# A change to a kernel

A Trainium2 kernel in raw Bass. Each change is traced through the code before it is run; then its result is given, and at the end why.

## The inputs

From the reference program:

~~~python
kernel_name = 'mk_vit_tower_postln_d1_tok_img256_r4_4946d8'
~~~

The reference program's inputs, by name, type and shape:

~~~text
x: float32 [32, 64, 64, 1]
L0_tok_p_w: float32 [3, 32]
L0_tok_p_b: float32 [32]
L0_tok_fw1: float32 [4, 32, 32, 12, 12, 2]
L0_tok_fw2: float32 [4, 32, 32, 12, 12, 2]
L0_tok_w_w: float32 [4, 32, 32]
L0_tok_w_b: float32 [4, 32]
L0_tok_bn_g: float32 [4, 32]
L0_tok_bn_b: float32 [4, 32]
L0_tok_q_w: float32 [32, 1]
L0_tok_q_b: float32 [1]
L0_attn_Wq: float32 [4, 64, 64]
L0_attn_Wk: float32 [4, 64, 64]
L0_attn_Wv: float32 [4, 64, 64]
L0_attn_Wo: float32 [4, 64, 64]
L0_attn_bo: float32 [4, 64]
L0_attn_ln1_g: float32 [4, 64]
L0_attn_ln1_b: float32 [4, 64]
L0_attn_W1: float32 [4, 64, 256]
L0_attn_b1: float32 [4, 256]
L0_attn_W2: float32 [4, 256, 64]
L0_attn_b2: float32 [4, 64]
L0_attn_ln2_g: float32 [4, 64]
L0_attn_ln2_b: float32 [4, 64]
L0_ffn_sW1: float32 [64, 64]
L0_ffn_sb1: float32 [64]
L0_ffn_sW2: float32 [64, 128]
L0_ffn_sb2: float32 [128]
L0_ffn_sW3: float32 [128, 64]
L0_ffn_sb3: float32 [64]
L0_ffn_eW1: float32 [4, 64, 128]
L0_ffn_eb1: float32 [4, 128]
L0_ffn_eW2: float32 [4, 128, 64]
L0_ffn_eb2: float32 [4, 64]
L0_ffn_eW3: float32 [4, 64, 64]
L0_ffn_eb3: float32 [4, 64]
L0_ffn_gW: float32 [64, 4]
L0_ffn_gb: float32 [4]
~~~

## The kernel

This version passes the check below. Parts that the changes do not touch are left out, as marked.

~~~python
import itertools
import numpy as np
import concourse.bass as bass
from concourse import mybir
from contextlib import ExitStack
LAYERS = 4
BATCH = 32
S = 64
CH = 32
MODES = 12
Q = 32
P = 128
# ... lines 13 to 61 left out
        for par in range(2):
# ... lines 63 to 91 left out
        both = np.einsum("jk,m->jkm", wave_x @ fx, wave_y @ fy)
# ... lines 93 to 108 left out
        pair, par = ky // 2, ky % 2
# ... lines 110 to 121 left out
        for part in range(4):
# ... lines 123 to 159 left out
def tower_kernel(nc, pixels, turned, weights, lift_rows, modes, table, grid, grid_spectra, tower_out):
# ... lines 161 to 166 left out
    KYP = MODES // 2
# ... lines 168 to 172 left out
    with ExitStack() as ctx:
        def sb(name, shape):
            return ctx.enter_context(nc.sbuf_tensor(name, shape, f32))
        def sem(name):
            return ctx.enter_context(nc.semaphore(name))
# ... lines 178 to 189 left out
        ps = ctx.enter_context(nc.psum_tensor("ps", [P, 4096], f32))
# ... lines 191 to 206 left out
        G = [A[:, 2048 * i:2048 * (i + 1)] for i in range(4)]
# ... lines 208 to 222 left out
        def bank(i, n=1):
            return ps[:, 512 * i:512 * (i + n)]
# ... lines 225 to 280 left out
        s_out = sem("s_out")
# ... lines 282 to 286 left out
        def _(sp):
# ... lines 288 to 317 left out
            sp.dma_start(kept_table, grid[:, GRID_ALL + L_TURNED:]).then_inc(s_out, 16)
            sp.wait_ge(s_out, 16)
# ... lines 320 to 322 left out
        def _(pool):
            def negate(l, ky):
                pool.wait_ge(s_rload[ky], 16 * (l + 1))
                nc.gpsimd.tensor_scalar(W[ky][:, :, 0:CH], W[ky][:, :, 0:CH], sign, 0.0, ALU.mult, ALU.add).then_inc(s_rky, 1)
# ... lines 327 to 331 left out
        def _(act):
            act.wait_ge(s_lift, 3)
            nc.scalar.copy(l_spec, bank(1)[:, 0:MODES * PAIRS]).then_inc(s_lspec, 1)
            scale, bias = small[:, 0:1], small[:, 1:2]
            for l in range(L):
                def relu(n):
                    pair = Vk[:, :, P * n:P * (n + 1)]
                    nc.scalar.activation(pair, pair, ACT.Relu, bias=bias, scale=scale).then_inc(s_relu, 1)
# ... lines 340 to 353 left out
                if l == L - 1:
# ... lines 355 to 369 left out
                    nc.scalar.activation(small[:, 10:11], small[:, 9:10], ACT.Sqrt).then_inc(s_sqrt, 1)
                    act.wait_ge(s_one, 1)
                    nc.scalar.copy(z_one[:, 0:384], bank(0)[:, 0:384]).then_inc(s_onea, 1)
                    act.wait_ge(s_oney, 1)
                    nc.scalar.copy(g_one[:, 0:512], bank(2)).then_inc(s_ga, 1)
                    act.wait_ge(s_pbias, 1)
                    act.wait_ge(s_u0, 1)
                    nc.scalar.activation(u_out[:, 0:512], bank(4), ACT.Identity, bias=small[:, 14:15], scale=1.0).then_inc(s_ua, 1)
                    break
                for q in range(OCT):
                    for r in range(4):
                        for h in range(2):
                            act.wait_ge(s_U, 2 * (UNITS * l + 4 * q + r) + h + 1)
                            nc.scalar.activation(Vm[:, 2 * h:2 * h + 2, r, 512 * q:512 * (q + 1)],
                                                 bank(half_of_u(q, r) + 2 * h, 2).rearrange("p (m n) -> p m n", m=2),
                                                 ACT.Identity, bias=w_bias[l]).then_inc(s_V, 1)
                act.wait_ge(s_bn, 3 * l + 3)
                nc.scalar.activation(small[:, 10:11], small[:, 9:10], ACT.Sqrt).then_inc(s_sqrt, 1)
        @block.vector
        def _(dve):
            chain = [0]
            def link(ins):
                chain[0] += 1
                ins.then_inc(s_chain, 1)
                dve.wait_ge(s_chain, chain[0])
            nc.vector.memset(ps[:, :], 0.0).then_inc(s_zero, 1)
# ... lines 396 to 408 left out
            def lifted(k):
# ... lines 410 to 412 left out
                for ky in range(2 * k, 2 * k + 2):
                    view = MZ[:, 512 * ky:512 * (ky + 1)].rearrange("p (i s) -> p i s", s=Q)
                    fixed = l_fixed[:, Q * ky:Q * (ky + 1)].unsqueeze(1).broadcast_to([P, PAIRS, Q])
                    nc.vector.scalar_tensor_tensor(out=view, in0=view, scalar=lift_col[:, 0:1], in1=fixed,
                                                   op0=ALU.mult, op1=ALU.add).then_inc(s_min, 1)
            for l in range(L):
# ... lines 419 to 450 left out
                if l == L - 1:
# ... lines 452 to 455 left out
                    for k in range(KYP):
# ... lines 457 to 467 left out
                        if k == 0:
# ... lines 469 to 473 left out
                            nc.vector.reduce_sum(tally[:, C_MEAN + 1:C_MEAN + 2], MZ[:, 0:32], mybir.AxisListType.X).then_inc(s_Z, 1)
# ... lines 475 to 480 left out
                    nc.vector.reduce_sum(small[:, 3:4], weighed[:, C_MEAN:C_ALL], mybir.AxisListType.X).then_inc(s_bn, 2)
# ... lines 482 to 490 left out
                    nc.vector.tensor_tensor(small[:, 15:16], small[:, 0:1], q_gain, ALU.mult).then_inc(s_p, 1)
                    dve.wait_ge(s_p, 1)
                    nc.vector.tensor_scalar(m_spectra, last_t[:, L_SPECTRA:L_SPECTRA + 48], small[:, 15:16], None,
                                            ALU.mult).then_inc(s_masks, 1)
                    dve.wait_ge(s_wp, 1)
                    link(nc.vector.tensor_copy(small[:, 17:18], bank(7)[:, 0:1]))
                    nc.vector.tensor_scalar(m_pixels, last_t[:, L_PIXELS:L_PIXELS + 256], small[:, 17:18], None,
                                            ALU.mult).then_inc(s_masks, 1)
                    link(nc.vector.tensor_tensor(small[:, 12:13], small[:, 0:1], small[:, 6:7], ALU.mult))
                    link(nc.vector.tensor_tensor(small[:, 12:13], bn_bias[l], small[:, 12:13], ALU.add))
                    nc.vector.tensor_tensor(small[:, 16:17], small[:, 12:13], q_gain, ALU.mult).then_inc(s_p, 1)
# ... lines 502 to 549 left out
                nc.vector.tensor_tensor(small[:, 4:5], small[:, 7:8], small[:, 7:8], ALU.mult).then_inc(s_bn, 1)
# ... lines 551 to 555 left out
                nc.vector.scalar_tensor_tensor(out=small[:, 1:2], in0=small[:, 0:1], scalar=small[:, 5:6], in1=bn_bias[l],
                                               op0=ALU.mult, op1=ALU.add).then_inc(s_norm, 1)
                dve.wait_ge(s_norm, l + 1)
        @block.tensor
        def _(pe):
            pe.wait_ge(s_zero, 1)
            pe.wait_ge(s_const, 96)
            nc.tensor.matmul(bank(2)[:, 0:P].rearrange("p (b c) -> p b c", b=4), lift,
                             conv_w[0].unsqueeze(1).broadcast_to([P, 4, CH]), start=True, stop=True).then_inc(s_lift, 1)
# ... lines 565 to 574 left out
            for l in range(L):
                layout = l % 2
                def forward_y(u):
# ... lines 578 to 580 left out
                    for yh in range(2):
                        for j in range(4):
                            for i in range(4):
                                rows = slice(Q * i, Q * (i + 1))
                                last = nc.tensor.matmul(bank(i)[Q * j:Q * (j + 1), :].rearrange("p (s k c) -> p s k c", s=2, k=8),
                                                        fwd_y[rows, Q * yh:Q * (yh + 1)],
                                                        T3[rows, j // 2, yh, slots, 8 * (j % 2):8 * (j % 2) + 8, :],
                                                        start=yh == 0, stop=yh == 1, tile_position=(Q * i, Q * j))
# ... lines 589 to 598 left out
                def convolve(m):
# ... lines 600 to 602 left out
                    for j in range(4):
                        for ii in range(2):
                            rows = slice(Q * (2 * (m % 2) + ii), Q * (2 * (m % 2) + ii + 1))
                            last = nc.tensor.matmul(bank(6 + ii)[Q * j:Q * (j + 1), :].rearrange("p (k n) -> p k n", k=4), conv_w[l][rows, :],
                                                    Vk[rows, 4 * j:4 * (j + 1), P * n:P * (n + 1)], start=True, stop=True,
                                                    tile_position=(rows.start, Q * j))
# ... lines 609 to 636 left out
                def grid_of(quad):
                    at = 512 * half_of_x(quad) + P * KYP
                    nc.tensor.matmul(ps[:, at:at + P], lift_w[0:64, :], grid_x[0:64, :], start=True, stop=True, tile_position=(0, 0))
                def inverse_x(quad, ks):
                    base = half_of_x(quad)
                    for k in ks:
                        for par in range(2):
                            rows = slice(64 * par, 64 * (par + 1))
                            at = 512 * (base + 2 * par) + P * k
                            last = nc.tensor.matmul(ps[:, at:at + P], MZ[rows, 1024 * k + P * quad:1024 * k + P * (quad + 1)],
                                                    inv_x[layout][rows, :], start=True, stop=True, tile_position=(64 * par, 0))
# ... lines 648 to 652 left out
                for k in range(KYP):
# ... lines 654 to 661 left out
                    for kx in range(MODES):
                        for par in range(2):
                            for kxh in range(2):
                                rows = slice(64 * kxh, 64 * (kxh + 1))
# ... lines 666 to 668 left out
                                last = nc.tensor.matmul(out.rearrange("p (i b) -> p i b", b=2),
                                                        W[ky][rows, kx, :], src, start=True, stop=True, tile_position=(64 * kxh, 64 * par))
# ... lines 671 to 673 left out
                    if l == L - 1:
# ... lines 675 to 677 left out
                        for par in range(2):
                            for kxh in range(2):
                                for ri in range(2):
                                    rows = slice(Q * (2 * kxh + ri), Q * (2 * kxh + ri + 1))
                                    at = Q * (2 * par + ri)
                                    ky = 2 * k + par
                                    src = MZ[rows, 512 * ky:512 * (ky + 1)].rearrange("p (i k b) -> p k i b", i=PAIRS, b=2)[:, 0:MODES]
                                    last = nc.tensor.matmul(bank(4 + kxh)[at:at + Q, 0:384].rearrange("p (k i b) -> p k i b", i=PAIRS, b=2),
                                                            conv_w[l][rows, :], src, start=True, stop=True, tile_position=(rows.start, at))
# ... lines 687 to 689 left out
                def unit(q, r):
                    base = half_of_u(q, r)
                    kernel, depth, back = (conv_w[l], Q, inv_y) if l else (lift_w[:, 0:CH], 1, grid_y)
                    def inverse_y(step):
                        for quad in range(2):
                            for h in range(2):
                                rows = slice(64 * h, 64 * (h + 1))
                                i = ((0, 2, 1, 3), (1, 3, 0, 2))[h][step]
                                x = Q * (16 * i + 4 * r)
                                at = 512 * (base + i) + 256 * quad + P * h
                                last = nc.tensor.matmul(ps[:, at:at + P], G[(2 * q + quad) % 4][rows, x:x + P], back[rows, :],
                                                        start=False, stop=step >= 2 and quad == 1, tile_position=(64 * h, 0))
                        return last
                    done = 2 * (UNITS * l + 4 * q + r)
                    for j in range(4):
                        for i in range(4):
                            rows = slice(Q * i, Q * i + depth)
                            nc.tensor.matmul(bank(base + i)[Q * j:Q * (j + 1), :], kernel[rows, :],
                                             Vm[rows, j, r, 512 * q:512 * (q + 1)], start=True, stop=False,
                                             tile_position=(Q * i, Q * j))
# ... lines 710 to 750 left out
            def warm(n):
                for _ in range(n):
                    nc.tensor.matmul(bank(7), first, tab[:, 0:512], start=True, stop=True)
            pe.wait_ge(s_square, 2 * PAIRS)
            warm(3)
            pe.wait_ge(s_bn, 3 * (L - 1) + 2)
            nc.tensor.matmul(bank(6)[:, 0:2], average, small[:, 2:4], start=True, stop=True).then_inc(s_join, 1)
            warm(3)
            pe.wait_ge(s_p, 1)
            nc.tensor.matmul(bank(7)[:, 0:1], last_t[0:Q, L_TURNED:], small[0:Q, 15:16], start=True, stop=True,
                             tile_position=(0, 0)).then_inc(s_wp, 1)
            pe.wait_ge(s_masks, 1)
            for k in range(KYP):
                for kxh in range(2):
                    at = Q * (k % 4)
                    last = nc.tensor.matmul(bank(kxh)[at:at + 8, 0:384], m_spectra[:, 8 * k:8 * (k + 1)],
                                            MZ[:, 1024 * k + 384 * kxh:1024 * k + 384 * (kxh + 1)],
                                            start=k < 4, stop=k >= 4 or k in (2, 3), tile_position=(0, at))
            last.then_inc(s_one, 1)
            def pixels_of(h, ks):
                for k in ks:
                    for b in range(2):
                        for kh in range(2):
                            at = 64 * b + Q * kh
                            nc.tensor.matmul(bank(4 + h)[at:at + Q, :], m_pixels[:, Q * k:Q * (k + 1)],
                                             Vk[:, 8 * kh + k, 512 * (2 * h + b):512 * (2 * h + b + 1)],
                                             start=k == 0, stop=False, tile_position=(0, at))
# ... lines 778 to 784 left out
            for h in range(2):
                for t in range(8):
                    for b in range(2):
                        for ri in range(2):
                            at = 64 * b + Q * ri
                            image = 16 * h + 8 * b + t
                            last = nc.tensor.matmul(bank(2 + h)[at:at + 2 * MODES, S * t:S * (t + 1)],
                                                    z_one[:, image:image + BATCH * (2 * MODES - 1) + 1:BATCH],
                                                    last_t[:, L_Y + S * ri:L_Y + S * (ri + 1)], start=True, stop=True, tile_position=(0, at))
# ... lines 794 to 802 left out
DEPTH = 4
EMB = 64
HEADS = 8
DH = EMB // HEADS
FF = 4 * EMB
TILES = BATCH * S // P
GROUPS = 4
GT = TILES // GROUPS
GP = GT // 2
GH = GT * HEADS
GW = GT * EMB
VW = P + 2
# ... lines 815 to 817 left out
NATURAL = 3 * P + 2 + EXPERTS
W_LN, W_B1, W_BO, W_LAYER = 896, 900, 902, 904
E_1, E_2, E_3, E_S1, E_S2, E_S3 = 0, 512, 768, 896, 1024, 1152
E_G, E_B1, E_B2, E_SB1, E_SB2, E_GB, E_B3, E_SB3, E_ALL = 1216, 1224, 1228, 1230, 1231, 1232, 1236, 1748, 1749
def token_layout(Wq, Wk, Wv, Wo, bo, ln1_g, ln1_b, W1, b1, W2, b2, ln2_g, ln2_b):
    out = np.zeros((DEPTH, P, W_LAYER), np.float32)
    for l in range(DEPTH):
        for par in range(2):
            rows = slice(EMB * par, EMB * (par + 1))
# ... lines 827 to 832 left out
            out[l, rows, W_BO] = bo[l]
            out[l, rows, W_BO + 1] = b2[l]
# ... lines 835 to 840 left out
def mixture_layout(sW1, sb1, sW2, sb2, sW3, sb3, eW1, eb1, eW2, eb2, eW3, eb3, gW, gb):
    out = np.zeros((P, E_ALL), np.float32)
    for par in range(2):
        rows = slice(EMB * par, EMB * (par + 1))
# ... lines 845 to 853 left out
            out[rows, E_B2 + ep] = eb2[2 * ep + par]
    for e in range(EXPERTS):
        out[:, E_2 + EMB * e:E_2 + EMB * (e + 1)] = eW2[e]
        out[:, E_B1 + e] = eb1[e]
        for t in range(TILES):
            at = E_B3 + EMB * (t % 8)
            out[EXPERTS * t + e, at:at + EMB] = eb3[e]
    out[:, E_S3:E_S3 + EMB] = sW3
    out[:, E_SB2] = sb2
# ... lines 863 to 869 stand in the diff
    for b, kh, i, k in itertools.product(range(2), range(2), range(4), range(8)):
        natural[b, kh, i, k, b, i, kh, k] = 1.0
    return np.concatenate([np.eye(P), own, np.eye(P) - np.kron(np.eye(2), np.full((EMB, EMB), 1.0 / EMB)), mean, prefer,
                           natural.reshape(P, P)], axis=1).astype(np.float32)
def token_kernel(nc, tower_out, layers, mixture, table, out):
    f32 = mybir.dt.float32
    ALU = mybir.AluOpType
    ACT = mybir.ActivationFunctionType
    X_AXIS = mybir.AxisListType.X
    SCALE = DH ** -0.25
    G = GROUPS
    NX = TILES * EMB
    with ExitStack() as ctx:
        def sb(name, shape):
            return ctx.enter_context(nc.sbuf_tensor(name, shape, f32))
        def sem(name):
            return ctx.enter_context(nc.semaphore(name))
        ctx.callback(shared.close)
        kept = rooms.pop()
        def in_room(i):
            return kept[:, KEPT_ALL + NX * i:KEPT_ALL + NX * (i + 1)]
        u0T = in_room(0)
        xT = in_room(1)
        sqT = in_room(2)
        h0T = in_room(3)
        hT = in_room(4)
        qs = in_room(5)
        qe = sb("qe", [P, NX])
        ks = sb("ks", [P, NX])
# ... lines 899 to 906 stand in the diff
        wsum = sb("wsum", [P, DEPTH, 4])
        bcol = sb("bcol", [P, 2 * DEPTH + 1])
        wm = sb("wm", [P, E_ALL])
        cst = sb("cst", [P, NATURAL])
        dev = sb("dev", [P, TILES])
        rdev = sb("rdev", [P, TILES])
        tiny = sb("tiny", [P, 2 + 4 * DEPTH + 3])
        st = sb("st", [P, 12, TILES])
        hst = sb("hst", [P, 4, TILES * HEADS])
        kst = sb("kst", [P, 4, TILES])
        gates = sb("gates", [P, 9, TILES * EXPERTS])
        ps = ctx.enter_context(nc.psum_tensor("tps", [P, 4096], f32))
        zT, zsq, nrm, coT, zb = qs, qe, ke, vs, ks
        ident, own, centre = (cst[:, P * i:P * (i + 1)] for i in range(3))
        mean, prefer = cst[:, 3 * P:3 * P + 2], cst[:, 3 * P + 2:3 * P + 2 + EXPERTS]
        u0, natural, first_centre = (kept[:, a:b] for a, b in ((KEPT_TOKENS, KEPT_TABLE), (KEPT_TABLE, KEPT_TABLE + P),
                                                               (KEPT_TABLE + P, KEPT_ALL)))
        def bank(g, i, at=0, n=GW):
            return ps[:, 512 * (2 * g + i) + at:512 * (2 * g + i) + at + n]
        def part(a, g, k=1):
            return a[:, k * GW * g:k * GW * (g + 1)]
        def stat(i, g):
            return st[:, i, GT * g:GT * (g + 1)]
# ... lines 930 to 937 left out
        s_bcol = sem("s_bcol")
        s_bc = sem("s_bc")
# ... lines 940 to 944 left out
        s_rb = sem("s_rb")
        s_tiny = sem("s_tiny")
        s_h0 = sem("s_h0")
        s_h = sem("s_h")
        s_kq = sem("s_kq")
        s_ks = sem("s_ks")
        s_qs = sem("s_qs")
        s_ke = sem("s_ke")
        s_qe = sem("s_qe")
# ... lines 954 to 963 stand in the diff
        s_oT = sem("s_oT")
        s_wo = sem("s_wo")
        s_x = sem("s_x")
        s_ff = sem("s_ff")
        s_gl = sem("s_gl")
        s_ff2 = sem("s_ff2")
        s_zsq = sem("s_zsq")
        s_zvar = sem("s_zvar")
        s_zdev = sem("s_zdev")
# ... lines 973 to 1002 left out
        h1 = sb("h1", [P, 18 * 512])
        h2 = sb("h2", [P, 12 * 512])
# ... lines 1005 to 1007 left out
        HALF = NX // 2
        def mbank(i, n=HALF):
            return ps[:, 512 * (i % 8):512 * (i % 8) + n]
# ... lines 1011 to 1025 left out
        def _(sp):
# ... lines 1027 to 1029 left out
            for h in range(2):
                sp.wait_ge(s_nrm, h + 1)
                for b in range(2):
                    rows, at = slice(S * b, S * (b + 1)), BATCH // 2 * h + 8 * b
                    sp.dma_start(out[at:at + 8].rearrange("t x y -> x t y"),
# ... lines 1035 to 1037 left out
        def _(pool):
            for l in range(DEPTH):
                for which in range(2):
                    pool.wait_ge(s_wl[l], 16)
                    for g in range(G):
                        pool.wait_ge(s_h0, (2 * l + which) * G + g + 1)
                        gain, bias = (wl[:, l, W_LN + 2 * which + i:W_LN + 2 * which + i + 1] for i in range(2))
                        nc.gpsimd.tensor_scalar(part(hT, g), part(h0T, g), gain, bias, ALU.mult, ALU.add).then_inc(s_h, 1)
            for g in range(G):
                pool.wait_ge(s_x, (2 * DEPTH - 2) * G + g + 1)
                nc.gpsimd.tensor_tensor(part(zb, g), part(xT, g), part(u0T, g), ALU.add).then_inc(s_zb, 1)
        @block.scalar
        def _(act):
            nc.scalar.dma_start(cst[:, :], table[:, 0:NATURAL]).then_inc(s_cst, 16)
            nc.scalar.dma_start(wl[:, 0, :], layers[0]).then_inc(s_wl[0], 16)
            for g in range(G):
                act.wait_ge(s_utr, g + 1)
                nc.scalar.copy(part(h0T, g), bank(g, 0)).then_inc(s_uraw, 1)
            act.wait_ge(s_tiny, 1)
            def deviation(n, ready, done):
                for g in range(G):
                    act.wait_ge(ready, n * G + g + 1)
                    nc.scalar.activation(dev[:, GT * g:GT * (g + 1)], bank(g, 0, 0, GT), ACT.Sqrt,
                                         bias=tiny[:, 0:1]).then_inc(done, 1)
            loads = [0]
            def preload(f):
                loads[0] += 1
                nc.scalar.activation(tiny[:, 1 + loads[0]:2 + loads[0]], tiny[:, 0:1], f)
            def square(l, which):
                for g in range(G):
                    n = 2 * l + which
                    if n:
                        act.wait_ge(s_x, (n - 1) * G + g + 1)
                    else:
                        act.wait_ge(s_u0T, g + 1)
                    nc.scalar.activation(part(sqT, g), part(xT if n else u0T, g), ACT.Square).then_inc(s_sq, 1)
            for l in range(DEPTH):
                preload(ACT.Sqrt)
# ... lines 1076 to 1096 stand in the diff
                for g in range(G):
                    act.wait_ge(s_ff, l * G + g + 1)
                    for c in range(2):
                        nc.scalar.activation(part(gl, g, 4)[:, 2 * GW * c:2 * GW * (c + 1)].rearrange("p (a n) -> p a n", a=2),
                                             bank(g, 0, 0, 1024).rearrange("p (a n) -> p a n", a=2)[:, :, GW * c:GW * (c + 1)],
                                             ACT.Gelu, bias=wl[:, l, W_B1 + c:W_B1 + c + 1]).then_inc(s_gl, 1)
            preload(ACT.Sqrt)
            for g in range(G):
                act.wait_ge(s_x, (2 * DEPTH - 1) * G + g + 1)
                nc.scalar.activation(part(sqT, g), part(xT, g), ACT.Square).then_inc(s_zsq, 1)
            deviation(0, s_zvar, s_zdev)
            preload(ACT.Exp)
# ... lines 1109 to 1120 left out
            nc.scalar.copy(coT[:, 0:P], mbank(MT, P)).then_inc(s_coT, 1)
# ... lines 1122 to 1126 left out
            preload(ACT.Sqrt)
# ... lines 1128 to 1130 left out
            for h in range(2):
                act.wait_ge(s_evar, h + 1)
                nc.scalar.activation(dev[:, 8 * h:8 * (h + 1)], mbank(MV + 3 * h, 8), ACT.Sqrt,
                                     bias=tiny[:, 0:1]).then_inc(s_edev, 1)
        @block.vector
        def _(dve):
            chain = [0]
            def link(ins):
                chain[0] += 1
                ins.then_inc(s_link, 1)
# ... lines 1141 to 1147 stand in the diff
            def centre_layer(l):
                dve.wait_ge(s_wl[l], 16)
                wo = wl[:, l, W_O:W_O + P].rearrange("p (a e) -> p a e", e=EMB)
                w2 = wl[:, l, W_2:W_2 + P].rearrange("p (a e) -> p a e", e=EMB)
                for i, w in enumerate((wo, w2)):
                    total = wsum[:, l, 2 * i:2 * i + 2]
                    link(nc.vector.reduce_sum(total, w, X_AXIS))
                    last = nc.vector.scalar_tensor_tensor(out=w, in0=total.unsqueeze(2).broadcast_to([P, 2, EMB]), scalar=-1.0 / EMB,
                                                          in1=w, op0=ALU.mult, op1=ALU.add)
                    last.then_inc(s_wcen, 1)
            def scaled(l, which):
                for g in range(G):
                    n = 2 * l + which
                    dve.wait_ge(s_ln, n * G + g + 1)
                    nc.vector.reciprocal(rdev[:, GT * g:GT * (g + 1)], dev[:, GT * g:GT * (g + 1)]).then_inc(s_r, 1)
                for g in range(G):
                    dve.wait_ge(s_rb, n * G + g + 1)
                    nc.vector.tensor_tensor(part(h0T, g), part(xT if n else u0T, g), bank(g, 0), ALU.mult).then_inc(s_h0, 1)
            def residual(l, which, done, b):
                for g in range(G):
# ... lines 1168 to 1171 left out
                    nc.vector.scalar_tensor_tensor(out=part(xT, g), in0=bank(g, b), scalar=bcol[:, 2 * l + which:2 * l + which + 1],
                                                   in1=part(zb if last_one else xT if l or which else u0T, g),
                                                   op0=ALU.add, op1=ALU.add).then_inc(s_x, 1)
            def centre_mixture():
                dve.wait_ge(s_wm, 16)
                third = [(wm[:, at:at + EMB * n].rearrange("p (n c) -> p n c", c=EMB), n) for at, n in ((E_3, 2), (E_S3, 1), (E_B3, 8))]
                for i, (w, n) in enumerate(third):
                    total = st[:, i, 0:n]
                    link(nc.vector.reduce_sum(total, w, X_AXIS))
                    nc.vector.scalar_tensor_tensor(out=w, in0=total.unsqueeze(2).broadcast_to([P, n, EMB]), scalar=-1.0 / EMB,
                                                   in1=w, op0=ALU.mult, op1=ALU.add).then_inc(s_scen, 1)
            for l in range(DEPTH):
# ... lines 1184 to 1191 stand in the diff
                    kmax = kst[:, 0, GT * g:GT * (g + n)].rearrange("p (g i) -> p g i", g=n)
                    hmax = hst[:, 0, GH * g:GH * (g + n)].rearrange("p (g h) -> p g h", g=n)
                    link(nc.vector.reduce_max(kmax, k4, X_AXIS))
                    nc.vector.tensor_tensor(ks[:, GW * g:GW * (g + n)].rearrange("p (g i n) -> p g i n", g=n, n=S), k4,
                                            kmax.unsqueeze(3).broadcast_to([P, n, GT, S]), ALU.subtract).then_inc(s_ks, n)
                    link(nc.vector.reduce_max(hmax, q4, X_AXIS))
                    nc.vector.tensor_tensor(qs[:, GW * g:GW * (g + n)].rearrange("p (g h d) -> p g h d", g=n, d=DH), q4,
                                            hmax.unsqueeze(3).broadcast_to([P, n, GH, DH]), ALU.subtract).then_inc(s_qs, n)
                for g in (0, 2):
# ... lines 1201 to 1227 stand in the diff
                if l + 1 < DEPTH:
                    centre_layer(l + 1)
                if l == 0:
                    centre_mixture()
                residual(l, 1, s_ff2, 0)
            for g in range(G):
                dve.wait_ge(s_zdev, g + 1)
                nc.vector.reciprocal(rdev[:, GT * g:GT * (g + 1)], dev[:, GT * g:GT * (g + 1)]).then_inc(s_zr, 1)
            for g in range(G):
                dve.wait_ge(s_zrb, g + 1)
                dve.wait_ge(s_x, (2 * DEPTH - 1) * G + g + 1)
                nc.vector.tensor_tensor(part(hT, g), part(xT, g), bank(g, 0), ALU.mult).then_inc(s_nT, 1)
# ... lines 1240 to 1244 left out
            def spread(i):
                return st[:, i, :].unsqueeze(2).broadcast_to(te)
            dve.wait_ge(s_sb3, 1)
            nc.vector.tensor_copy(bcol[:, 2 * DEPTH:2 * DEPTH + 1], mbank(5, 1)).then_inc(s_sb3, 1)
            link(nc.vector.tensor_tensor(gate(2), mbank(7, TILES * EXPERTS).rearrange("p (t e) -> p t e", e=EXPERTS),
                                         wm[:, E_GB:E_GB + EXPERTS].unsqueeze(1).broadcast_to(te), ALU.add))
            link(nc.vector.reduce_max(st[:, 9, :], gate(2), X_AXIS))
            nc.vector.tensor_tensor(gate(0), gate(2), spread(9), ALU.subtract).then_inc(s_glog, 1)
            dve.wait_ge(s_gexp, 1)
            link(nc.vector.reduce_sum(st[:, 9, :], gate(1), X_AXIS))
            link(nc.vector.reciprocal(st[:, 10, :], st[:, 9, :]))
            link(nc.vector.tensor_tensor(gate(2), gate(1), spread(10), ALU.mult))
            def pick_first(values, best, top, chosen):
                link(nc.vector.tensor_tensor(gate(4), gate(values), spread(best), ALU.is_ge))
                link(nc.vector.tensor_tensor(gate(4), gate(4), prefer.unsqueeze(1).broadcast_to(te), ALU.mult))
                link(nc.vector.reduce_max(st[:, top, :], gate(4), X_AXIS))
                link(nc.vector.tensor_tensor(gate(chosen), gate(4), spread(top), ALU.is_ge))
            link(nc.vector.reduce_max(st[:, 9, :], gate(2), X_AXIS))
            pick_first(2, 9, 11, 3)
            link(nc.vector.scalar_tensor_tensor(out=gates[:, 5, :], in0=gates[:, 3, :], scalar=-2.0, in1=gates[:, 2, :],
                                                op0=ALU.mult, op1=ALU.add))
            link(nc.vector.reduce_max(st[:, 10, :], gate(5), X_AXIS))
# ... lines 1267 to 1270 left out
            link(nc.vector.reciprocal(st[:, 10, :], st[:, 9, :]))
            link(nc.vector.tensor_tensor(gate(4), gate(6), spread(8), ALU.mult))
            link(nc.vector.tensor_tensor(gate(4), gate(4), gate(3), ALU.add))
            nc.vector.tensor_tensor(gate(7), gate(4), spread(10), ALU.mult)
            nc.vector.tensor_tensor(gate(8), gate(4), spread(10), ALU.mult).then_inc(s_coef, 1)
# ... lines 1276 to 1279 left out
            for half in range(2):
                for n in range(4):
# ... lines 1282 to 1285 left out
                    nc.vector.tensor_tensor(dst, dst, mbank(MC[4 * half + n]), ALU.mult).then_inc(s_hs, 1)
# ... lines 1287 to 1292 left out
            for h in range(2):
                dve.wait_ge(s_m3, h + 1)
                nc.vector.scalar_tensor_tensor(out=zT[:, HALF * h:HALF * (h + 1)], in0=mbank(M3 + h), scalar=bcol[:, 2 * DEPTH:2 * DEPTH + 1],
                                               in1=hT[:, HALF * h:HALF * (h + 1)], op0=ALU.add, op1=ALU.add).then_inc(s_zT, 1)
            for h in range(2):
                dve.wait_ge(s_edev, h + 1)
                link(nc.vector.reciprocal(rdev[:, 8 * h:8 * (h + 1)], dev[:, 8 * h:8 * (h + 1)]))
                dve.wait_ge(s_etr, h + 1)
                nc.vector.tensor_tensor(nrm[:, HALF * h:HALF * (h + 1)].rearrange("p (t e) -> p t e", e=EMB),
                                        mbank(MO + h).rearrange("p (t e) -> p t e", e=EMB),
                                        rdev[:, 8 * h:8 * (h + 1)].unsqueeze(2).broadcast_to([P, 8, EMB]), ALU.mult).then_inc(s_nrm, 1)
        @block.tensor
        def _(pe):
            for g in range(G):
                for t in range(GP):
                    last = nc.tensor.matmul(bank(g, 0, P * t, P), part(u0, g)[:, P * t:P * (t + 1)], natural, start=True, stop=True)
                last.then_inc(s_utr, 1)
            for g in range(G):
# ... lines 1311 to 1319 stand in the diff
                return last
            def spread_over_features(g):
                for t in range(GP):
                    for par in range(2):
                        r = rdev[:, GT * g + 2 * t + par:GT * g + 2 * t + par + 1].broadcast_to([P, EMB])
                        last = nc.tensor.matmul(bank(g, 0, P * t, P)[EMB * par:EMB * (par + 1), :], r, ident, start=True, stop=True)
                return last
            def variance(l, which):
                n = 2 * l + which
                for g in range(G):
                    pe.wait_ge(s_sq, n * G + g + 1)
                    token_variance(g).then_inc(s_var, 1)
                for g in range(G):
                    pe.wait_ge(s_r, n * G + g + 1)
                    spread_over_features(g).then_inc(s_rb, 1)
# ... lines 1335 to 1391 stand in the diff
                    pe.wait_ge(s_h, (2 * l + 1) * G + g + 1)
                    for c in range(2):
                        for par in range(2):
                            rows = slice(EMB * par, EMB * (par + 1))
                            last = nc.tensor.matmul(bank(g, par, GW * c), w[rows, W_1 + P * c:W_1 + P * (c + 1)],
                                                    part(hT, g)[rows, :], start=True, stop=True, tile_position=(EMB * par, 0))
                    last.then_inc(s_ff, 1)
                pe.wait_ge(s_wcen, 2 * l + 2)
                for g in range(G):
                    pe.wait_ge(s_gl, 2 * (l * G + g + 1))
                    for c in range(2):
                        for par in range(2):
                            last = nc.tensor.matmul(bank(g, 0)[EMB * par:EMB * (par + 1), :], w[:, W_2 + EMB * c:W_2 + EMB * (c + 1)],
                                                    part(gl, g, 4)[:, GW * (2 * c + par):GW * (2 * c + par + 1)],
# ... lines 1406 to 1414 left out
            nc.tensor.matmul(mbank(5, 1), centre, wm[:, E_SB3:E_SB3 + 1], start=True, stop=True).then_inc(s_sb3, 1)
# ... lines 1416 to 1421 left out
            def freed(at):
                was = at - 8
# ... lines 1424 to 1431 left out
            def first_layer(i):
# ... lines 1433 to 1437 left out
                if i < 16:
                    half, e, par = i // 8, (i // 2) % 4, i % 2
                    rows = slice(EMB * par, EMB * (par + 1))
                    last = nc.tensor.matmul(mbank(M1 + i), wm[rows, E_1 + HID * e:E_1 + HID * (e + 1)],
                                            hT[rows, HALF * half:HALF * (half + 1)], start=True, stop=True, tile_position=(EMB * par, 0))
# ... lines 1443 to 1457 left out
            nc.tensor.transpose(mbank(MT, P), gates[:, 7:9, :].rearrange("p a n -> p (a n)"), ident).then_inc(s_ctr, 1)
# ... lines 1459 to 1468 left out
            def shared_second(i):
                half, par = (i - 4) // 2, i % 2
                rows = slice(EMB * par, EMB * (par + 1))
                freed(M2[i])
                free_after(s_m1v, s_m1a, first_v, 17 + half)
                nc.tensor.matmul(mbank(M2[i]), wm[rows, E_S2:E_S2 + P], h1[rows, HALF * (16 + half):HALF * (17 + half)],
                                 start=True, stop=True, tile_position=(EMB * par, 0)).then_inc(s_m2, 1)
            def tile_of(half, par, n):
                return 8 * half + 2 * n + par
            def spread_gates(half):
                for ep in range(2):
                    for par in range(2):
                        freed(MC[4 * half + 2 * ep + par])
                    for n in range(4):
                        for par in range(2):
                            at = EMB * par + Q * half
                            rows = slice(at, at + Q)
                            for e2 in range(2):
                                one = EMB * par + EXPERTS * tile_of(half, par, n) + 2 * ep + e2
                                last = nc.tensor.matmul(mbank(MC[4 * half + 2 * ep + par])[EMB * e2:EMB * (e2 + 1), P * n:P * (n + 1)],
                                                        ident[rows, one:one + 1].broadcast_to([Q, EMB]), coT[rows, 0:P],
                                                        start=True, stop=True, tile_position=(at, EMB * e2))
# ... lines 1491 to 1502 left out
            for half in range(2):
# ... lines 1504 to 1506 left out
                for ep in range(2):
                    for par in range(2):
                        at = HALF * (8 * half + 2 * ep + par)
                        nc.tensor.matmul(dst[par], wm[:, E_3 + EMB * ep:E_3 + EMB * (ep + 1)], h2[:, at:at + HALF], start=ep == 0, stop=False)
                for par in range(2):
                    at = HALF * (4 + 2 * half + par)
                    nc.tensor.matmul(dst[par], wm[:, E_S3:E_S3 + EMB], h2[:, at:at + HALF], start=False, stop=False)
                rows = slice(Q * half, Q * (half + 1))
                for n in range(4):
                    for par in range(2):
                        at = E_B3 + EMB * (tile_of(half, par, n) % 8)
                        last = nc.tensor.matmul(dst[par][:, P * n:P * (n + 1)], wm[rows, at:at + EMB], coT[rows, 0:P],
                                                start=False, stop=n == 3, tile_position=(Q * half, EMB * par))
                last.then_inc(s_m3, 1)
            for h in range(2):
                pe.wait_ge(s_zT, h + 1)
                for t in range(4 * h, 4 * (h + 1)):
                    last = nc.tensor.transpose(mbank(MO + h)[:, P * (t % 4):P * (t % 4 + 1)], zT[:, P * t:P * (t + 1)], ident)
# ... lines 1525 to 1559 left out
~~~

## The check

Each version is built for the chip and then run in the instruction-level simulator with its race detector on. The run must end, and the outputs must be finite and agree with the reference within bounds. A version can fail by a data race, a semaphore race, a deadlock, NaN or inf, wrong values, a read of memory that it has not written, or a refusal by the build. The simulator fills memory that was never written with NaN and refuses most reads of bytes that still belong to an earlier tile.

## Change 1, to the kernel above

~~~diff
--- before.py
+++ after.py
@@ -863,7 +863,7 @@
     out[:, E_GB:E_GB + EXPERTS] = gb
     return out
 def token_constants():
-    own = np.kron(np.eye(2 * HEADS), np.ones((DH, DH)))
+    own = np.tile(np.kron(np.eye(HEADS), np.ones((DH, DH))), (2, 2))
     mean = np.kron(np.eye(2), np.full((EMB, 1), 1.0 / EMB))
     prefer = np.tile(np.arange(EXPERTS, 0.0, -1.0), (P, 1))
     natural = np.zeros((2, 2, 4, 8, 2, 4, 2, 8))
@@ -899,8 +899,8 @@
         ke = sb("ke", [P, NX])
         kqT = sb("kqT", [P, GROUPS, 2, GW])
         vs = sb("vs", [P, TILES // 2 * VW])
-        vt = vs[:, :].rearrange("p (n e) -> p n e", e=VW)
-        cx = sb("cx", [P, 2 * NX])
+        vt = vs[:, :].rearrange("p (n a e) -> p n a e", a=2, e=EMB + 1)
+        cx = sb("cx", [P, NX])
         oT = sb("oT", [P, NX])
         gl = sb("gl", [P, 4 * NX])
         wl = sb("wl", [P, DEPTH, W_LAYER])
@@ -954,10 +954,14 @@
         s_v = sem("s_v")
         s_vs = sem("s_vs")
         s_ones = sem("s_ones")
+        s_hsum = sem("s_hsum")
         s_qn = sem("s_qn")
         s_ktr = sem("s_ktr")
         s_qtr = sem("s_qtr")
-        s_kqT = sem("s_kqT")
+        s_kT = sem("s_kT")
+        s_qT = sem("s_qT")
+        s_krec = sem("s_krec")
+        s_oTv = sem("s_oTv")
         s_ctx = sem("s_ctx")
         s_cx = sem("s_cx")
         s_out = sem("s_attn")
@@ -1076,21 +1080,44 @@
                 square(l, 0)
                 deviation(2 * l, s_var, s_ln)
                 preload(ACT.Exp)
-                for g in range(G):
+                def k_exponential(g):
                     act.wait_ge(s_ks, l * G + g + 1)
                     nc.scalar.activation(part(ke, g), part(ks, g), ACT.Exp, scale=SCALE).then_inc(s_ke, 1)
+                def q_exponential(g):
                     act.wait_ge(s_qs, l * G + g + 1)
                     nc.scalar.activation(part(qe, g), part(qs, g), ACT.Exp, scale=SCALE).then_inc(s_qe, 1)
+                def v_copy(g):
                     act.wait_ge(s_v, l * G + g + 1)
-                    nc.scalar.copy(vt[:, GP * g:GP * (g + 1), 0:P], bank(g, 1).rearrange("p (t e) -> p t e", e=P)).then_inc(s_vs, 1)
-                for g in range(G):
+                    nc.scalar.copy(vt[:, GP * g:GP * (g + 1), :, 0:EMB],
+                                   bank(g, 1).rearrange("p (t a e) -> p t a e", t=GP, a=2)).then_inc(s_vs, 1)
+                def k_copy(g):
                     act.wait_ge(s_ktr, l * G + g + 1)
+                    nc.scalar.copy(kqT[:, g, 0, :], bank(g, 1, GW)).then_inc(s_kT, 1)
+                for g in range(2):
+                    k_exponential(g)
+                    q_exponential(g)
+                    v_copy(g)
+                for g in range(2, G):
+                    v_copy(g)
+                for g in range(2):
+                    k_copy(g)
+                for g in range(2, G):
+                    k_exponential(g)
+                for g in range(2, G):
+                    k_copy(g)
+                for g in range(2, G):
+                    q_exponential(g)
+                preload(ACT.Sqrt)
+                for g in range(G):
+                    act.wait_ge(s_krec, 2 * l + g // 2 + 1)
                     act.wait_ge(s_qtr, l * G + g + 1)
-                    nc.scalar.copy(kqT[:, g].rearrange("p a n -> p (a n)"), bank(g, 0, 0, 2 * GW)).then_inc(s_kqT, 1)
-                preload(ACT.Sqrt)
+                    for i in range(GT):
+                        last = nc.scalar.activation(kqT[:, g, 1, S * i:S * (i + 1)], bank(g, 0, GW + S * i, S), ACT.Identity,
+                                                    scale=kst[:, 2, GT * g + i:GT * g + i + 1])
+                    last.then_inc(s_qT, 1)
                 for g in range(G):
                     act.wait_ge(s_out, l * G + g + 1)
-                    nc.scalar.copy(part(oT, g), bank(g, 0)).then_inc(s_oT, 1)
+                    nc.scalar.copy(part(oT, g)[0:EMB, :], bank(g, 0)[0:EMB, :]).then_inc(s_oT, 1)
                 square(l, 1)
                 deviation(2 * l + 1, s_var, s_ln)
                 preload(ACT.Gelu)
@@ -1141,7 +1168,7 @@
                 dve.wait_ge(s_link, chain[0])
             dve.wait_ge(s_cst, 16)
             nc.vector.memset(tiny[:, 0:1], EPS).then_inc(s_tiny, 1)
-            nc.vector.memset(vt[:, :, P:VW], 1.0).then_inc(s_ones, 1)
+            nc.vector.memset(vt[:, :, :, EMB:EMB + 1], 1.0).then_inc(s_ones, 1)
             for g in range(G):
                 dve.wait_ge(s_ucen, g + 1)
                 nc.vector.tensor_copy(part(u0T, g), bank(g, 1)).then_inc(s_u0T, 1)
@@ -1184,8 +1211,12 @@
                 scaled(l, 0)
                 if l == 0:
                     centre_layer(0)
+                dve.wait_ge(s_bcol, l + 1)
+                nc.vector.tensor_copy(bcol[:, 2 * l:2 * l + 2], bank(3, 1, GW, 2)).then_inc(s_bc, 1)
                 for g, n in ((0, 1), (1, 1), (2, 2)):
                     dve.wait_ge(s_kq, l * G + g + n)
+                    if n == 2:
+                        dve.wait_ge(s_vs, l * G + g + 1)
                     both = ps[:, 1024 * g:1024 * (g + n)].rearrange("p (g n) -> p g n", g=n)
                     k4 = both[:, :, 0:GW].rearrange("p g (i n) -> p g i n", n=S)
                     q4 = both[:, :, GW:2 * GW].rearrange("p g (h d) -> p g h d", d=DH)
@@ -1201,27 +1232,27 @@
                     dve.wait_ge(s_qe, l * G + g + 2)
                     q3 = qe[:, GW * g:GW * (g + 2)].rearrange("p (h d) -> p h d", d=DH)
                     hsum, hrec = hst[:, 1, GH * g:GH * (g + 2)], hst[:, 2, GH * g:GH * (g + 2)]
-                    link(nc.vector.reduce_sum(hsum, q3, X_AXIS))
+                    nc.vector.reduce_sum(hsum, q3, X_AXIS).then_inc(s_hsum, 1)
+                    for of in range(g, g + 2):
+                        dve.wait_ge(s_ctx, l * G + of + 1)
+                    sums = ps[:, 1024 * g:1024 * (g + 2)].rearrange("p (g b n) -> p g b n", g=2, b=2)[:, :, :, EMB:EMB + EMB + 2:EMB + 1]
+                    krec = kst[:, 2, GT * g:GT * (g + 2)].rearrange("p (g t b) -> p g b t", g=2, b=2)
+                    nc.vector.reciprocal(krec, sums).then_inc(s_krec, 1)
+                    dve.wait_ge(s_hsum, 2 * l + g // 2 + 1)
                     link(nc.vector.reciprocal(hrec, hsum))
                     nc.vector.tensor_tensor(qs[:, GW * g:GW * (g + 2)].rearrange("p (h d) -> p h d", d=DH), q3,
                                             hrec.unsqueeze(2).broadcast_to([P, 2 * GH, DH]), ALU.mult).then_inc(s_qn, 2)
-                def context(g, b, t):
-                    return bank(g, b, VW * t, P)
-                for first_g, n in ((0, 1), (1, 3)):
-                    for g in range(first_g, first_g + n):
-                        dve.wait_ge(s_ctx, l * G + g + 1)
-                    sums = ps[:, 1024 * first_g:1024 * (first_g + n)].rearrange("p (g b n) -> p g b n", g=n, b=2)[:, :, :, P:P + VW + 1:VW]
-                    krec = kst[:, 2, GT * first_g:GT * (first_g + n)].rearrange("p (g t b) -> p g b t", g=n, b=2)
-                    link(nc.vector.reciprocal(krec, sums))
-                    for g in range(first_g, first_g + n):
-                        for t in range(GP):
-                            for b in range(2):
-                                i = GT * g + 2 * t + b
-                                last = nc.vector.scalar_tensor_tensor(out=cx[:, P * i:P * (i + 1)], in0=context(g, b, t),
-                                                                      scalar=kst[:, 2, i:i + 1], in1=own, op0=ALU.mult, op1=ALU.mult)
-                        last.then_inc(s_cx, 1)
-                dve.wait_ge(s_bcol, l + 1)
-                nc.vector.tensor_copy(bcol[:, 2 * l:2 * l + 2], bank(3, 1, 0, 2)).then_inc(s_bc, 1)
+                for g in range(G):
+                    dve.wait_ge(s_qtr, l * G + g + 1)
+                    dve.wait_ge(s_ctx, l * G + g + 1)
+                    context = ps[:, 1024 * g:1024 * (g + 1)].rearrange("p (b n) -> p b n", b=2)[:, :, 0:VW]
+                    nc.vector.tensor_tensor(part(cx, g).rearrange("p (t b n) -> p b t n", b=2, n=EMB),
+                                            context.rearrange("p b (t n) -> p b t n", t=GP)[:, :, :, 0:EMB],
+                                            own[:, 0:EMB].unsqueeze(1).unsqueeze(1).broadcast_to([P, 2, GP, EMB]),
+                                            ALU.mult).then_inc(s_cx, 1)
+                for g in range(G):
+                    dve.wait_ge(s_out, l * G + g + 1)
+                    nc.vector.tensor_copy(part(oT, g)[EMB:P, :], bank(g, 1)[EMB:P, :]).then_inc(s_oTv, 1)
                 dve.wait_ge(s_bc, l + 1)
                 residual(l, 0, s_wo, 1)
                 scaled(l, 1)
@@ -1311,9 +1342,9 @@
                 pe.wait_ge(s_uraw, g + 1)
                 nc.tensor.matmul(bank(g, 1), first_centre, part(h0T, g), start=True, stop=True).then_inc(s_ucen, 1)
             pe.wait_ge(s_cst, 16)
-            def warm(n):
+            def warm(n, g, i, at):
                 for _ in range(n):
-                    nc.tensor.matmul(bank(0, 1, GW), centre, cst[:, 0:GW], start=True, stop=True)
+                    nc.tensor.matmul(bank(g, i, at), centre, cst[:, 0:GW], start=True, stop=True)
             def token_variance(g):
                 for t in range(GP):
                     last = nc.tensor.matmul(bank(g, 0, 2 * t, 2), part(sqT, g)[:, P * t:P * (t + 1)], mean, start=True, stop=True)
@@ -1335,57 +1366,64 @@
             for l in range(DEPTH):
                 w = wl[:, l, :]
                 if l:
-                    warm(2)
+                    warm(2, 0, 1, GW)
                 variance(l, 0)
                 pe.wait_ge(s_wl[l], 16)
+                nc.tensor.matmul(bank(3, 1, GW, 2), centre, w[:, W_BO:W_BO + 2], start=True, stop=True).then_inc(s_bcol, 1)
                 for g in range(G):
                     pe.wait_ge(s_h, 2 * l * G + g + 1)
                     h = part(hT, g)
                     nc.tensor.matmul(bank(g, 0), w[:, W_K:W_K + P], h, start=True, stop=True)
+                    if g == G - 1:
+                        pe.wait_ge(s_bc, l + 1)
                     for i, done in enumerate((s_kq, s_v)):
                         for t in range(GP):
                             last = nc.tensor.matmul(bank(g, i, GW * (1 - i))[:, P * t:P * (t + 1)], h[:, P * t:P * (t + 1)],
                                                     w[:, W_QV + P * i:W_QV + P * (i + 1)], start=True, stop=True)
                         last.then_inc(done, 1)
-                pe.wait_ge(s_vs, l * G + 1)
-                for g in range(G):
-                    pe.wait_ge(s_ke, l * G + g + 1)
-                    pe.wait_ge(s_qs, l * G + g + 1)
-                    for t in range(GP):
-                        last = nc.tensor.transpose(bank(g, 0, P * t, P), part(ke, g)[:, P * t:P * (t + 1)], ident)
-                    last.then_inc(s_ktr, 1)
-                    if g % 2:
-                        warm(3 if g == 1 else 2)
+                pe.wait_ge(s_ones, 1)
+                for first_g in (0, 2):
+                    for g in range(first_g, first_g + 2):
+                        pe.wait_ge(s_vs, l * G + g + 1)
+                        pe.wait_ge(s_ke, l * G + g + 1)
+                        for t in range(GP):
+                            last = nc.tensor.transpose(bank(g, 1, GW + P * t, P), part(ke, g)[:, P * t:P * (t + 1)], ident)
+                        last.then_inc(s_ktr, 1)
+                    pe.wait_ge(s_qs, l * G + first_g + 2)
+                    warm(2, first_g, 0, 0)
+                    for g in range(first_g, first_g + 2):
+                        pe.wait_ge(s_kT, l * G + g + 1)
+                        for t in range(GP):
+                            for b in range(2):
+                                for par in range(2):
+                                    rows = slice(S * b, S * (b + 1))
+                                    at = P * t + EMB * par
+                                    last = nc.tensor.matmul(bank(g, b, (EMB + 1) * t, EMB + 1)[EMB * par:EMB * (par + 1), :],
+                                                            kqT[rows, g, 0, at:at + EMB], vt[rows, GP * g + t, par, :],
+                                                            start=True, stop=True, tile_position=(S * b, EMB * par))
+                        last.then_inc(s_ctx, 1)
                 for g in range(G):
                     pe.wait_ge(s_qn, l * G + g + 1)
                     for t in range(GP):
                         last = nc.tensor.transpose(bank(g, 0, GW + P * t, P), part(qs, g)[:, P * t:P * (t + 1)], ident)
                     last.then_inc(s_qtr, 1)
                     if g == 1:
-                        warm(4)
-                pe.wait_ge(s_ones, 1)
-                for g in range(G):
-                    pe.wait_ge(s_kqT, l * G + g + 1)
-                    pe.wait_ge(s_vs, l * G + g + 1)
-                    for t in range(GP):
-                        for b in range(2):
-                            rows = slice(S * b, S * (b + 1))
-                            last = nc.tensor.matmul(bank(g, b, VW * t, VW), kqT[rows, g, 0, P * t:P * (t + 1)],
-                                                    vt[rows, GP * g + t, :], start=True, stop=True,
-                                                    tile_position=(S * b, 0))
-                    last.then_inc(s_ctx, 1)
+                        pe.wait_ge(s_krec, 2 * l + 2)
+                        warm(2, 3, 1, GW)
                 for g in range(G):
                     pe.wait_ge(s_cx, l * G + g + 1)
+                    pe.wait_ge(s_qT, l * G + g + 1)
                     for i in range(GT):
-                        last = nc.tensor.matmul(bank(g, 0, S * i, S), part(cx, g, 2)[:, P * i:P * (i + 1)],
-                                                kqT[:, g, 1, S * i:S * (i + 1)], start=True, stop=True)
+                        for par in range(2):
+                            rows = slice(EMB * par, EMB * (par + 1))
+                            last = nc.tensor.matmul(bank(g, par, S * i, S)[rows, :], part(cx, g)[rows, EMB * i:EMB * (i + 1)],
+                                                    kqT[rows, g, 1, S * i:S * (i + 1)], start=True, stop=True,
+                                                    tile_position=(EMB * par, EMB * par))
                     last.then_inc(s_out, 1)
-                nc.tensor.matmul(bank(3, 1, 0, 2), centre, w[:, W_BO:W_BO + 2], start=True, stop=True).then_inc(s_bcol, 1)
                 pe.wait_ge(s_wcen, 2 * l + 1)
                 for g in range(G):
                     pe.wait_ge(s_oT, l * G + g + 1)
-                    if g == G - 1:
-                        pe.wait_ge(s_bc, l + 1)
+                    pe.wait_ge(s_oTv, l * G + g + 1)
                     nc.tensor.matmul(bank(g, 1), w[:, W_O:W_O + P], part(oT, g), start=True, stop=True).then_inc(s_wo, 1)
                 variance(l, 1)
                 for g in range(G):
~~~

### Trace

1. Inventory, in diff order.
- `own` becomes a tiled 64-wide head mask.
- `vt` becomes `[P, 8, 2, 65]`, and `cx` halves to NX.
- New semaphores are `s_hsum`, `s_kT`, `s_qT`, `s_krec`, `s_oTv`; `s_kqT` goes.
- ACT is reordered: k copies from `bank(g,1,GW)`, scaled q copies from `bank(g,0,GW..)`, and only the lower half of `oT`.
- The ones memset moves to column 64.
- DVE copies `bcol` early from `bank(3,1,GW,2)`, gains an `s_vs` wait, takes `krec` early, does one masked `cx` product per group, and copies the upper half of `oT`.
- PE gets a new `warm`, an early `bcol` matmul, k transposes into `bank(g,1,GW)`, contexts in 64x65 blocks, and outputs in 64x64 blocks over two banks.

2. Constants: TILES=16, GT=4, GP=2, GH=32, GW=256, VW=130, NX=1024. `bank(g,i)` is bank 2g+i. VW/2=65, so `vs` splits exactly into `a=2, e=65`. `part(cx, g)` is 256 columns and 4*256=1024 fills `cx`.

3. Mask. `np.tile(kron(eye(8), ones(8,8)), (2,2))` is 128x128, so the table width is unchanged. `own[:, 0:EMB]` holds the 64x64 block diagonal on both partition halves. Broadcast to `[P,2,2,64]`, it matches `context` `[P,b,t,64]` and the output view.

4. Context values. K is feature-major: partition 64par+f, column 128t+64b+s. The transpose gives `kqT[(b,s), g, 0, 128t+64par+f]`. The matmul takes rows of b, columns `at:at+EMB`, and `vt[rows, GP*g+t, par, :]`, so partition 64par+f of bank(g,b), columns 65t..65t+64, holds the context with the k sum at 65t+64. The sums slice `64:130:65` picks 64 and 129, right for t=0 and t=1. `krec` is stored at GT*g+2t+b, the i that ACT reads in `kst[:, 2, GT*g+i]`. Scaling q by 1/ksum per feature is equivalent to scaling the context rows.

5. Output values. `cx` column 64(2t+b) is 64i; the rhs is `kqT[rows, g, 1, S*i:...]`. Parity par lands in bank(g,par), partitions 64par onward. ACT takes the lower rows from bank(g,0), DVE the upper from bank(g,1), giving the old (par,e) layout of `oT`. The values agree.

6. Could row tiles collide? In the context, row tile S*b writes bank(g,b); in the output, row tile EMB*par writes bank(g,par). Different row tiles have different banks. Start partitions are 0 and 64, so positions match.

7. `bcol`. PE writes bank 7 column 256 after `variance(l,0)`, when older readers are finished. DVE copies it, and `pe.wait_ge(s_bc, l + 1)` stands before the g=3 v matmuls. The g=3 K matmul goes to bank 6. DVE reaches the copy after `scaled`, which needs nothing later from PE, so there is no cycle.

8. Waits, l=0. ACT runs k,q,v for 0 and 1, v for 2 and 3, k copies 0 and 1, k exponentials 2 and 3, k copies 2 and 3, then q exponentials 2 and 3. DVE for (2,2) waits `s_kq>=4`, `s_vs>=3`; the third v copy needs only groups 0 and 1 from DVE. PE then needs `s_ke` 1 and 2, `s_qs>=2`, `s_kT` 1 and 2. Its second pass needs `s_ke` 3 and 4, `s_qs>=4`, `s_kT` 3 and 4. All are supplied. Layer 3 adds 12 to each count, with `s_krec` and `s_hsum` ending at 8. No cycle appears.

9. PE overwrites. The k transpose into bank(g,1) follows `s_vs`. `warm(2, first_g, 0, 0)` follows `s_qs`, so the DVE q read is over. The context follows `s_kT`. The q transpose into bank(g,0) follows `s_qn`, hence the DVE sums read. `warm(2, 3, 1, GW)` follows `s_krec` 2l+2. The output follows both `s_cx` and `s_qT`. W_O into bank(g,1) follows `s_oT` and `s_oTv`. Those places are ordered.

10. The removed q/k copy used to finish before the context existed. Is ACT now ordered against DVE in bank(g,0)? ACT waits for `s_krec` and `s_qtr`, then reads `bank(g, 0, GW + S * i, S)`. DVE waits for `s_qtr` and `s_ctx`, then reads `ps[:, 1024 * g:1024 * (g + 1)]`, columns 0:130 of banks 2g and 2g+1. At g=0 both read bank 0 on all partitions: ACT columns 256..511, DVE columns 0..129. `s_qT` and `s_cx` are awaited only by PE, so neither reader waits for the other. The Trainium skill on PSUM (PSUM — Partial Sum Buffer) says ScalarE and VectorE accesses to one bank and quadrant collide even when both are reads at disjoint columns, and must be guarded by bank. No line closes this.

11. Can they overlap in time? At g=0 ACT may lead while DVE finishes the second `qn`. ACT needs four small activations per group against one 256-element DVE product, so either can catch the other by g=2 or 3, where both are released by the same `s_qtr` values. An overlap is possible and unordered.

12. The added `s_vs>=3` keeps ACT's read of bank 5 ahead of the DVE view spanning banks 4 to 6. That view actually touches only banks 4 and 6, so PE's later k transpose into bank 5 is not a real collision. The wait suggests that ACT/DVE reads matter, though it proves nothing about the detector.

13. Remaining items. `s_ones` precedes the first context, and v copies write columns 0:64 only. `s_krec` covers the ACT scale read; `s_hsum` covers the dependent reciprocal. The operands of `cx` are one PSUM and one SBUF input. Callers of `warm` in lines left out are undecided.

14. Weighing: layouts, counts and PE ordering hold. The one open place is the unordered ACT and DVE access to bank(g,0) in step 10, a PSUM bank conflict by the hardware rule. The doubt is whether the detector counts two reads. The forecast is a bank conflict, held with moderate confidence.

Verdict before the run: it fails with a data race (chance of passing: 49 in 100).

### Result

The version failed with a data race.

~~~text
PsumBankConflict: PSUM bank conflict (core 0): DVE READ(tps) and the earlier Activation READ(tps) both use PSUM bank 0, partitions 0-31, and nothing orders them: the earlier instruction is Activation instruction #227 and engine DVE is only synchronized with Activation instructions through #222.
Prior Instruction I-6415 : ACT Activation out=[dt.float32@kqT_set+448:[[2048, 128], [1, 64]]] in=[dt.float32@tps_set+448:[[4096, 128], [1, 64]], 0, dt.float32@kst_set+35:[[64, 128], [1, 1]], 0] func=ActivationFunctionType.Identity  update:S[s_qT]++1
Current Instruction I-6967 : DVE TensorTensor wait:S[s_ctx]>=1 out=[dt.float32@cx_set:[[1024, 128], [64, 2], [128, 2], [1, 64]]] in=[dt.float32@tps_set:[[4096, 128], [512, 2], [65, 2], [1, 64]], dt.float32@cst_set+128:[[390, 128], [0, 2], [0, 2], [1, 64]]] op=AluOpType.mult  update:S[s_cx]++1
~~~

## Trying a fix

Step 10 found this fault. Activation #227 is the last scaled q copy of group 0 (`tps_set+448`). The DVE product I-6967 waits only for `s_ctx` and `s_qtr`, and neither covers #227; DVE knows Activation only through #222. It must also follow that group's `s_qT`.

~~~diff
--- before.py
+++ after.py
@@ -1244,5 +1244,5 @@
                                             hrec.unsqueeze(2).broadcast_to([P, 2 * GH, DH]), ALU.mult).then_inc(s_qn, 2)
                 for g in range(G):
-                    dve.wait_ge(s_qtr, l * G + g + 1)
+                    dve.wait_ge(s_qT, l * G + g + 1)
                     dve.wait_ge(s_ctx, l * G + g + 1)
                     context = ps[:, 1024 * g:1024 * (g + 1)].rearrange("p (b n) -> p b n", b=2)[:, :, 0:VW]
~~~

ACT waits for `s_qtr` before the four copies that end in `s_qT`, so the new wait orders DVE after both the q transposes and the ACT reads, in every group and layer. ACT needs only `s_krec` and `s_qtr` there, and both `s_krec` updates precede the product loop on DVE, so no cycle arises. The halves of `oT` come from different banks. A fault in code that the first run never reached remains possible. Chance of passing: 87 in 100.

The patched version passed the check.

The run confirms that the `s_qT` wait closes the reported fault and that the new order brings no deadlock; it was not run on a chip. The patch cures the fault. It gives up the chance that ACT's four scaled q copies and DVE's `cx` product of the same group overlap, or that the product runs ahead of the copies. The opposite order, ACT waiting for `s_cx` before its copies, would also separate the two readers; no run tested it.

## Why change 1 failed

The rule that decides the case is in the message and in the Trainium skill on PSUM (PSUM — Partial Sum Buffer): two engines that touch one bank and quadrant need an order between them, even if both read and their columns are disjoint.

Before the change that order ran through PE. ACT's copy signalled `s_kqT`, PE waited for it before the context matmuls, and DVE waited for `s_ctx`.

A chip would be harmed if the reads overlap: the same page says that ScalarE and VectorE reads of one bank and quadrant raise the error and mostly return wrong data. The overlap itself was not run on a chip.

The trace in hindsight. The forecast was right, and by the real cause. Step 10 decided it.

One detail in it is false: "columns 0:130 of banks 2g and 2g+1", and with it "DVE columns 0..129". The view takes `[:, :, :, 0:EMB]` of two 65-wide blocks, so it reads 0–63 and 65–128 and skips the two sum columns.

The result settles step 14's doubt "whether the detector counts two reads": it does. The report states a missing order, not an overlap in time. Step 13 left callers of `warm` in lines left out undecided; the patched version passed the check.

To carry over. When a copy out of PSUM moves or is split between ScalarE and VectorE, check each bank and quadrant that both engines touch for an order between the two, by a direct wait or through a third engine. A shared PE producer and a shared PE consumer do not order two readers, even at disjoint columns.
